# A change to a kernel

A Trainium2 kernel in raw Bass. Each change is traced through the code before it is run; then its result is given, and at the end why.

## The inputs

From the reference program:

~~~python
kernel_name = 'mk_xattn_ffn_d2_seqx_r8_65f710'
~~~

The reference program's inputs, by name, type and shape:

~~~text
x: float32 [64, 128, 128]
ctx_1024: float32 [64, 77, 128]
L0_xattn_Wq: float32 [128, 128]
L0_xattn_bq: float32 [128]
L0_xattn_Wk: float32 [128, 128]
L0_xattn_bk: float32 [128]
L0_xattn_Wv: float32 [128, 128]
L0_xattn_bv: float32 [128]
L0_xattn_Wo: float32 [128, 128]
L0_xattn_bo: float32 [128]
L0_ffn_norm1_w: float32 [128]
L0_ffn_norm2_w: float32 [128]
L0_ffn_Wq: float32 [128, 128]
L0_ffn_Wdkv: float32 [64, 128]
L0_ffn_Wuk: float32 [128, 64]
L0_ffn_Wuv: float32 [128, 64]
L0_ffn_Wo: float32 [128, 128]
L0_ffn_ln_g: float32 [64]
L0_ffn_ln_b: float32 [64]
L0_ffn_gate_w: float32 [4, 128]
L0_ffn_gate_b: float32 [4]
L0_ffn_W1: float32 [4, 512, 128]
L0_ffn_b1: float32 [4, 512]
L0_ffn_W2: float32 [4, 128, 512]
L0_ffn_b2: float32 [4, 128]
L1_xattn_Wq: float32 [128, 512]
L1_xattn_Wk: float32 [128, 512]
L1_xattn_Wv: float32 [128, 512]
L1_xattn_Wo: float32 [512, 128]
L1_xattn_bo: float32 [128]
L1_ffn_router_w: float32 [8, 128]
L1_ffn_expert_w1: float32 [8, 512, 128]
L1_ffn_expert_w2: float32 [8, 128, 512]
~~~

## The kernel

This version passes the check below. Parts that the changes do not touch are left out, as marked.

~~~python
import numpy as np
from contextlib import ExitStack
import concourse.bass as bass
from concourse import mybir
F32 = mybir.dt.float32
F16 = mybir.dt.float16
BF16 = mybir.dt.bfloat16
U16 = mybir.dt.uint16
I32 = mybir.dt.int32
ALU = mybir.AluOpType
ACT = mybir.ActivationFunctionType
AX = mybir.AxisListType
P = 128
D = 128
NB = 64
KC = 77
GB = 4
NG = NB // GB
TG = GB * P
# ... lines 20 to 31 left out
SPLIT_COLS = [
    ("ctx", NB * KC),
# ... lines 34 to 51 left out
def lin(g, mult, add=0):
    i, c = g
    return mult * c + add if i is None else i * (2 * mult) + (mult * c + add)
def shift(g, by):
    return g[0], g[1] + by
def is_first(g):
    return g[0] is None and g[1] == 0
def wait(engine, semaphore, value):
    if isinstance(value, int) and value <= 0:
        return
    engine.wait_ge(semaphore, value)
def settle(engine, c):
    engine.sem_inc(c["passed"], 1)
def pair(g):
    return g[0], g[1] // 2
def lin2(h, mult, add=0):
    i, k = h
    return mult * k + add if i is None else i * mult + (mult * k + add)
# ... lines 70 to 77 left out
class Parts:
    def __init__(self, hi, lo):
        self.hi, self.lo = hi, lo
    def of(self, name, start, width, rows=P):
        a = OFF[name] + start
        return self.hi[:rows, bass.ds(a, width)], self.lo[:rows, bass.ds(a, width)]
def product(pe, out, left, right, first=True, last=True, check=True):
# ... lines 85 to 89 left out
def load_and_split(nc, c, src, pairs):
    n, STAGES = NSPLIT // CH, 4
    hi, lo = c["parts"].hi, c["parts"].lo
    with ExitStack() as ctx:
# ... lines 94 to 107 left out
        def _(act):
            for k in range(n):
                act.wait_ge(loaded[k % STAGES], 16 * (k // STAGES + 1))
                act.activation(hi[:, k * CH:(k + 1) * CH], stage[:, k % STAGES, :], ACT.Copy).then_inc(hi_done, 1)
        @block.vector
        def _(dve):
            dve.memset(c["Ks"][:].bitcast(F32), 0.0).then_inc(zeroed, 1)
            dve.memset(c["ng"][:].bitcast(F32), 0.0).then_inc(zeroed, 1)
            for k in range(n):
                dve.wait_ge(hi_done, k + 1)
                dve.tensor_tensor(lo[:, k * CH:(k + 1) * CH], stage[:, k % STAGES, :], hi[:, k * CH:(k + 1) * CH],
# ... lines 119 to 124 left out
def narrow_attention(nc, c, X, Y, latent):
# ... lines 126 to 130 left out
    with ExitStack() as ctx:
# ... lines 132 to 178 left out
        oh_done, ol_done, wo_ready, res_done = sem("oh_done"), sem("ol_done"), sem("wo_ready"), sem("res_done")
# ... lines 180 to 195 left out
        def slot(b, half, g, nxt, nxt2):
            what = slots.get((b, half))
            if what in ("x", "lat", "latT"):
                return (what, shift(g, 2), 2) if nxt2 else (None, None, 0)
            return (what, shift(g, 1), 1) if what and nxt else (None, None, 0)
# ... lines 201 to 203 left out
        def earlier(g, b, by):
            if b >= by:
                return g, b - by
            return None if is_first(g) else (shift(g, -1), b - by + GB)
# ... lines 208 to 233 left out
        def _(pe):
            pe.wait_ge(zeroed, 3)
            def project(what, g, p):
# ... lines 237 to 242 left out
                elif what in ("q", "qs"):
                    wait(pe, evac, use(g, "x") + 1)
                    mm = product(pe, pP[:, :TG], W.of(f"{tag}_{what}", 0, D), (xh[:], xl[:]))
                elif what in ("k", "ks") and not latent:
                    mm = product(pe, pP[:, :GB * KC], W.of("a_k", 0, D), W.of("ctx", lin(g, GB * KC), GB * KC))
                elif what in ("k", "ks"):
                    pe.wait_ge(lat_lo, lin(g, 1, 1))
                    mm = product(pe, pP[:, :TG], W.of(f"m_{what}", 0, D, LAT), (lh[:], ll[:]))
                elif what == "v":
# ... lines 252 to 258 left out
                elif what == "lat":
# ... lines 260 to 263 left out
                elif what == "latT":
# ... lines 265 to 268 left out
            def maxima(p, b, half, g):
                wait(pe, m_max, lin(g, 2 * GB, 2 * b + half))
                if b == 0 and half == 0:
                    stacked(pe, shift(g, 1))
# ... lines 273 to 321 left out
            def turn_heads(g, b):
                pe.wait_ge(os_kept, lin(g, GB, b + 1))
                wait(pe, res_done, lin(g, GB, b))
# ... lines 325 to 346 left out
            def step(g, p, b, nxt, nxt2):
                gn, pn, bn = (g, p, b + 1) if b < GB - 1 else (shift(g, 1), 1 - p, 0)
                gp, pp, bp = (g, p, b - 1) if b else (shift(g, -1), 1 - p, GB - 1)
                more = nxt or b < GB - 1
                before = b > 0 or not is_first(g)
                two = earlier(g, b, 2)
                max_transpose(g, p, b)
                what, gw, far = slot(b, 0, g, nxt, nxt2)
# ... lines 355 to 363 left out
                if before:
# ... lines 365 to 367 left out
                what, gw, far = slot(b, 1, g, nxt, nxt2)
# ... lines 369 to 371 left out
                if before:
# ... lines 373 to 383 left out
        def _(act):
            def part(what, g):
# ... lines 386 to 392 left out
                elif what in ("q", "k") and not latent:
# ... lines 394 to 397 left out
                elif what in ("qs", "ks"):
# ... lines 399 to 402 left out
                elif what == "latT":
# ... lines 404 to 437 left out
            def step(g, p, b, nxt, nxt2):
                one, two = earlier(g, b, 1), earlier(g, b, 2)
                what, gw, far = slot(b, 0, g, nxt, nxt2)
# ... lines 441 to 447 left out
                if latent and b == 1 and nxt2:
                    squares(shift(g, 2))
                what, gw, far = slot(b, 1, g, nxt, nxt2)
# ... lines 451 to 463 left out
        def _(dve):
# ... lines 465 to 483 left out
            def rms_rows(g):
                dve.wait_ge(ms_done, lin(g, 1, 1))
                if not is_first(g):
# ... lines 487 to 490 left out
            def part(what, g, p):
# ... lines 492 to 499 left out
                elif what in ("q", "k") and not latent:
                    hi, lo, n = (qh, ql, TG) if what == "q" else (kh, kl, GB * KC)
                    dve.wait_ge(hi_made, hi_count(g, what))
                    dve.scalar_tensor_tensor(lo[:, :n], pP[:, :n], SM("b" + what), hi[:, :n], ALU.add,
                                             ALU.subtract).then_inc(evac, 1)
                elif what in ("q", "qs", "k", "ks"):
# ... lines 506 to 513 left out
                elif what == "v":
# ... lines 515 to 520 left out
                elif what == "lat":
# ... lines 522 to 533 left out
                elif what == "latT":
# ... lines 535 to 571 left out
            def residual(g, b):
# ... lines 573 to 575 left out
                dve.tensor_tensor(R[:, n, :], pO[:, :D].rearrange("p (o d) -> p o d", o=1), R[:, n, :],
                                  ALU.add).then_inc(res_done, 1)
# ... lines 578 to 592 left out
            def step(g, p, b, nxt, nxt2):
                gn, pn, bn = (g, p, b + 1) if b < GB - 1 else (shift(g, 1), 1 - p, 0)
                gp, pp, bp = (g, p, b - 1) if b else (shift(g, -1), 1 - p, GB - 1)
                more = nxt or b < GB - 1
                before = b > 0 or not is_first(g)
                two = earlier(g, b, 2)
                keep_max(g, b)
                what, gw, far = slot(b, 0, g, nxt, nxt2)
                if what:
                    part(what, gw, (p + far) % 2)
# ... lines 603 to 608 left out
                if b == 0 and nxt2:
                    norm_stats(shift(g, 2))
                if b == 1 and nxt2:
                    norm_rows(shift(g, 2))
                if latent and b == 2 and nxt2:
                    rms_rows(shift(g, 2))
# ... lines 615 to 617 left out
                what, gw, far = slot(b, 1, g, nxt, nxt2)
                if what:
                    part(what, gw, (p + far) % 2)
                if before:
# ... lines 622 to 631 left out
        def _(pool):
# ... lines 633 to 653 left out
            def rope(what, g):
                if what in ("qs", "ks"):
                    k = 0 if what == "qs" else 1
                    hi, lo = (qh, ql) if what == "qs" else (kh, kl)
# ... lines 658 to 662 left out
                    pool.tensor_tensor(lo[:], t1[:, k, :], hi[:], ALU.subtract).then_inc(rope_lo, 1)
                elif what == "latT":
# ... lines 665 to 667 left out
                elif what == "lat":
# ... lines 669 to 675 left out
            def step(g, p, b, nxt, nxt2):
                if b == 0 and nxt2:
                    rows(shift(g, 2))
                for half_ in (0, 1):
                    what, gw, far = slot(b, half_, g, nxt, nxt2)
                    if what:
                        rope(what, gw)
                if b == 1 and nxt2:
                    squares(shift(g, 2))
# ... lines 685 to 687 left out
            else:
                rows((None, 0))
                rows((None, 1))
                def ahead(g, p, nxt, nxt2):
                    if nxt2:
                        rows(shift(g, 2))
                groups(pool, ahead)
        @block.sync
        def _(sp):
# ... lines 697 to 700 left out
            def step(g, p, b, nxt, nxt2):
                if b == 0 and nxt:
                    stack(sp, shift(g, 1), 1 - p, "q")
                    stack(sp, shift(g, 1), 1 - p, "k")
# ... lines 705 to 707 left out
CAP = NB * P + TS
RING = 8
BS = 8
KEEP = 3
NSUP = NB // BS
NOWHERE = 1 << 20
def tile_count(choices, experts):
    return (choices * NB * P + experts * (TS - 1)) // TS
class Routing:
    def __init__(self, nc, c, ctx, second, X, S):
# ... lines 718 to 721 left out
        E, NR = self.E, self.NR
# ... lines 723 to 737 left out
        self.chosen, self.either = sb("chosen", [P, 2 * GB, NR, E], F16), sb("either", [P, 2 * GB, E], F16)
# ... lines 739 to 743 left out
        self.lo_made, self.scored, self.kept, self.own = sem("lo_made"), sem("scored"), sem("kept"), sem("own")
        self.differed, self.exp_done, self.shared = sem("differed"), sem("exp_done"), sem("shared")
        self.ranked, self.placed, self.indexed = sem("ranked"), sem("placed"), sem("indexed")
# ... lines 747 to 750 left out
    def free_rows(self, engine, g):
        i, r = g
        before = 16 * GB * self.NR
        wait(engine, self.sent[r % 4], before * (r // 4) if i is None else i * (before // 2) + before * (r // 4))
# ... lines 755 to 760 left out
    def turn(self, pe, g, bank, part):
        n = GB // self.parts
        pe.wait_ge(self.rows, lin(g, GB, n * (part + 1)))
        for b in range(n):
            mm = pe.transpose(bank[:, b * P:(b + 1) * P], self.R[:, g[1] % 4, n * part + b, 0, 0:D],
                              self.c["ident"][:])
        mm.then_inc(self.turned, 1)
    def score(self, pe, g, bank):
# ... lines 769 to 779 left out
        mm.then_inc(self.scored, 1)
    def rank(self, pe, h, bank):
        E, n = self.E, 2 * GB
        out, total = bank[:, 0:n * E].rearrange("p (b e) -> p b e", e=E), bank[:, n * E:n * E + E]
        pe.wait_ge(self.shared, lin2(h, 1, 1))
        pe.matmul(out, self.earlier[:], self.either[:], start=True, stop=False, skip_group_check=True)
        for b in range(n - 1):
            pe.matmul(out[:, b + 1:, :], self.ones16[:], self.either[:, b:b + 1, :].to_broadcast([P, n - 1 - b, E]),
                      start=False, stop=b == n - 2, skip_group_check=True)
        for b in range(n):
            mm = pe.matmul(total, self.ones16[:], self.either[:, b, :], start=False, stop=b == n - 1,
                           skip_group_check=True)
        mm.then_inc(self.ranked, 1)
# ... lines 793 to 809 left out
    def hi(self, act, g, bank, part):
        n = TG // self.parts
        act.wait_ge(self.turned, lin(g, self.parts, part + 1))
        wait(act, self.scored, lin(g, 1, 0))
        scale = {} if self.second else {"scale": self.c["small"]("n2")}
        act.activation(self.XH[:, n * part:n * part + n], bank[:, 0:n], ACT.Copy, **scale).then_inc(self.hi_made, 1)
# ... lines 816 to 829 left out
    def lo(self, dve, g, bank, part):
        n = TG // self.parts
        s = slice(n * part, n * part + n)
        dve.wait_ge(self.hi_made, lin(g, self.parts, part + 1))
        if self.second:
            dve.tensor_tensor(self.XL[:, s], bank[:, 0:n], self.XH[:, s], ALU.subtract).then_inc(self.lo_made, 1)
        else:
            dve.scalar_tensor_tensor(self.XL[:, s], bank[:, 0:n], self.c["small"]("n2"), self.XH[:, s], ALU.mult,
                                     ALU.subtract).then_inc(self.lo_made, 1)
    def after(self, dve, h, n, instruction):
        instruction.then_inc(self.own, 1)
        dve.wait_ge(self.own, lin2(h, self.OWN, n))
# ... lines 842 to 845 left out
        self.after(dve, h, n, dve.tensor_reduce(out=value[:], in_=logits[:], op=ALU.max, axis=AX.X))
# ... lines 847 to 851 left out
    def keep(self, dve, g, bank):
        E, first = self.E, (g[1] % 2) * GB
        dve.wait_ge(self.scored, lin(g, 1, 1))
        dve.tensor_copy(self.logits[:, first:first + GB],
                        bank[:, first * E:(first + GB) * E].rearrange("p (t e) -> p t e", e=E)).then_inc(self.kept, 1)
    def pick(self, dve, h):
        logits, chosen = self.logits, self.chosen
        dve.wait_ge(self.kept, lin2(h, 2, 2))
        self.first_max(dve, h, 1, self.v1, chosen[:, :, 0, :])
        if self.second:
            self.after(dve, h, 6, dve.scalar_tensor_tensor(logits[:], chosen[:, :, 0, :], -3.0e38, logits[:], ALU.mult,
                                                           ALU.add))
            self.first_max(dve, h, 7, self.v2, chosen[:, :, 1, :])
            dve.tensor_tensor(self.d1[:], self.v2[:], self.v1[:], ALU.subtract).then_inc(self.differed, 1)
            dve.tensor_tensor(self.either[:], chosen[:, :, 0, :], chosen[:, :, 1, :], ALU.add).then_inc(self.shared, 1)
        else:
            dve.tensor_copy(self.either[:], chosen[:, :, 0, :]).then_inc(self.shared, 1)
    def weigh(self, dve, h):
        slot = self.pair_rows(h)
        first = lambda r: slot[:, :, r, D + 1:D + 2].rearrange("p b o -> p (b o)")
        dve.wait_ge(self.exp_done, lin2(h, 1, 1))
        self.after(dve, h, 16, dve.tensor_scalar(self.v1[:], self.d2[:], 1.0, None, ALU.add))
        self.after(dve, h, 17, dve.reciprocal(first(0), self.v1[:]))
        dve.tensor_tensor(first(1), first(0), self.d2[:], ALU.mult).then_inc(self.weighed, 1)
    def stand(self, dve, h, bank):
        E, NR, n = self.E, self.NR, 12 if self.second else 6
        running, blocks = self.c["running"], 2 * GB
        dve.wait_ge(self.ranked, lin2(h, 1, 1))
        self.after(dve, h, n, dve.tensor_tensor(
            self.place[:, :, 0, :], bank[:, 0:blocks * E].rearrange("p (b e) -> p b e", e=E),
            running[:, :, :E].to_broadcast([P, blocks, E]), ALU.add))
        dve.tensor_tensor(running[:, 0, :E], running[:, 0, :E], bank[:, blocks * E:blocks * E + E],
                          ALU.add).then_inc(self.placed, 1)
        dve.wait_ge(self.placed, lin2(h, 1, 1))
        self.after(dve, h, n + 1, dve.tensor_tensor(self.spot[:], self.place[:].to_broadcast([P, blocks, NR, E]),
                                                    self.chosen[:], ALU.mult))
        self.after(dve, h, n + 2, dve.tensor_reduce(out=self.slots[:], in_=self.spot[:], op=ALU.add, axis=AX.X))
        ids = self.pair_rows(h)[:, :, :, D:D + 1].rearrange("p b r o -> p b (r o)").bitcast(I32)
        dve.tensor_copy(ids, self.ids[:].rearrange("p (b r) -> p b r", r=NR))
        self.after(dve, h, n + 3, dve.tensor_scalar(self.ids[:], self.ids[:], blocks * P * NR, None, ALU.add))
        dve.tensor_copy(self.index[:, h[1] % 2], self.slots[:]).then_inc(self.indexed, 1)
# ... lines 893 to 901 left out
    def exponent(self, pool, h):
        pool.wait_ge(self.differed, lin2(h, 1, 1))
        pool.tensor_tensor(self.d2[:], self.c["euler"][:, 0:2 * GB], self.d1[:], ALU.pow).then_inc(self.exp_done, 1)
# ... lines 905 to 907 left out
    def send(self, pool, h, first, count):
        q = h[1] % 2
        pool.wait_ge(self.indexed, lin2(h, 1, 1))
        if self.second:
            pool.wait_ge(self.weighed, lin2(h, 1, 1))
            pool.wait_ge(self.copied, lin2(h, 2, 2))
        settle(pool, self.c)
        for n in range(first, first + count):
            b, r = n // self.NR, n % self.NR
            slot = 2 * q + b // GB
            pool.indirect_dma_start(
                out=self.rows_dram, out_offset=bass.IndirectOffsetOnAxis(ap=self.index[:, q, b, r:r + 1], axis=0),
                in_=self.R[:, slot, b % GB, r, :], in_offset=None).then_inc(self.sent[slot], 16)
# ... lines 921 to 923 left out
class Tables:
    def __init__(self, nc, c, ctx, second, spare):
        self.c = c
        self.E, NR = (E1, 2) if second else (E0, 1)
        self.K, M = tile_count(NR, self.E), NB * P // TS
# ... lines 929 to 954 left out
    def count(self, dve):
        E, K, M = self.E, self.K, NB * P // TS
# ... lines 957 to 997 left out
def wide_attention(nc, c, X, late, late_hi, late_lo):
    CL = NLATE // NG
    W = c["parts"]
    HB = WH_ // 2
    with ExitStack() as ctx:
# ... lines 1003 to 1008 left out
        route = Routing(nc, c, ctx, True, X, X)
# ... lines 1010 to 1025 left out
        pO, pP, pY, pR = pb("pO", [P, HB, P]), pb("pP", [P, 512]), pb("pY", [P, 512]), pb("pR", [P, 512])
        experts_bank = pY[:, 2 * D:]
        zeroed, x_norm, ln_st, ln_agg, ln_rstd = (sem("zeroed"), sem("x_norm"), sem("ln_st"), sem("ln_agg"),
                                                  sem("ln_rstd"))
        own, used, hi_made, evac = sem("own"), sem("used"), sem("hi_made"), sem("evac")
        x_turned, x_hi, x_lo = sem("x_turned"), sem("x_hi"), sem("x_lo")
        v_ready, v_kept = sem("v_ready"), sem("v_kept")
        s_ready, m_max, neg, exp_done = sem("s_ready"), sem("m_max"), sem("neg"), sem("exp_done")
        rec_done, shared, w_turned, w_kept = sem("rec_done"), sem("shared"), sem("w_turned"), sem("w_kept")
        pv_ready, oh_done, ol_done, wo_ready, res_done = (sem("pv_ready"), sem("oh_done"), sem("ol_done"),
                                                          sem("wo_ready"), sem("res_done"))
        block = ctx.enter_context(nc.Block())
        def use(g, what, b=0):
            return lin(g, 2 * GB, 2 * b + int(what == "k"))
        def earlier(g, b, by):
            if b >= by:
# ... lines 1042 to 1052 stand in the diff
            finish()
        LAST, BEFORE = (None, NG - 1), (None, NG - 2)
        ENDING, END = pair((None, NG - 3)), pair(LAST)
        @block.tensor
        def _(pe):
            def project(what, g, b):
                wait(pe, evac, use(g, what, b))
                if what == "q":
                    pe.wait_ge(x_lo, lin(g, 1, 1))
                    mm = product(pe, pP[:, :TG], W.of("w_q", b * P, P), (xh[:], xl[:]))
                else:
                    mm = product(pe, pP[:, :GB * KC], W.of("w_k", b * P, P), W.of("ctx", lin(g, GB * KC), GB * KC))
                mm.then_inc(used, 1)
            def turn_rows(g):
                pe.wait_ge(x_norm, lin(g, GB, GB))
                for t in range(GB):
                    mm = pe.transpose(pR[:, t * P:(t + 1) * P], xn[:, t, :], c["ident"][:])
                mm.then_inc(x_turned, 1)
            def project_values(g, b):
                wait(pe, v_kept, lin(g, GB, b))
                scored = routed(g)[1]
                if b == 0:
                    pe.wait_ge(x_lo, NG if g[0] is None and g[1] >= NG - 2 else lin(g, 1, 2))
                elif b == 1 and scored:
                    pe.wait_ge(route.lo_made, lin(scored, 1, 1))
                product(pe, pR[:KC, :], W.of("ctx", lin(g, GB * KC, b * KC), KC),
# ... lines 1079 to 1107 left out
            def project_output(g, b):
                pe.wait_ge(oh_done, lin(g, GB, b + 1))
                pe.wait_ge(ol_done, lin(g, GB, b + 1))
                wait(pe, res_done, lin(g, GB, b))
                settle(pe, c)
                for k in range(HB):
                    product(pe, pY[:, :D], (oh[:, b % 2, k, :], ol[:, b % 2, k, :]), W.of("w_o", k * D, D),
                            first=k == 0, last=False)
                bh, bl = W.of("w_bo", 0, D)
                pe.matmul(pY[:, :D], c["row0"][:], bh, start=False, stop=False)
                pe.matmul(pY[:, :D], c["row0"][:], bl, start=False, stop=True).then_inc(wo_ready, 1)
            def begin():
                turn_rows((None, 0))
                for b in range(HB):
                    project("q", (None, 0), b)
                    project("k", (None, 0), b)
# ... lines 1124 to 1145 stand in the diff
                    project("q", shift(g, 1), b)
                if three:
                    wait(pe, res_done, lin(three[0], GB, three[1]))
                    routing(g, b)
                    project_output(*three)
                if one:
                    turn_weights(*one)
# ... lines 1153 to 1167 stand in the diff
                project_output(LAST, GB - 2)
                values(LAST, GB - 1)
                pe.wait_ge(v_kept, NB)
# ... lines 1171 to 1176 stand in the diff
                route.score(pe, LAST, experts_bank)
                pe.wait_ge(route.kept, lin(LAST, 1, 1))
                route.rank(pe, END, experts_bank)
            walk(pe, begin, step, finish)
        @block.scalar
        def _(act):
            def part(what, g, p, b):
                act.wait_ge(used, use(g, what, b) + 1)
                if what == "q":
                    act.activation(Qh[:, p, b, :], pP[:, :TG], ACT.Copy).then_inc(hi_made, 1)
                else:
                    act.activation(Kh[:, p, b, :], pP[:, :GB * KC], ACT.Copy).then_inc(hi_made, 1)
            def rows_hi(g):
                act.wait_ge(x_turned, lin(g, 1, 1))
                act.activation(xh[:], pR[:, :TG], ACT.Copy).then_inc(x_hi, 1)
            def keep_values(g, b):
                act.wait_ge(v_ready, lin(g, GB, b + 1))
                wait(act, pv_ready, lin(g, GB, b - GB + 1))
                act.activation(V[:KC, b].rearrange("k h d -> k (h d)"), pR[:KC, :], ACT.Copy).then_inc(v_kept, 1)
# ... lines 1196 to 1203 left out
                ac.then_inc(exp_done, 1)
            def keep_weights(g, b):
                act.wait_ge(w_turned, lin(g, GB, b + 1))
                wait(act, pv_ready, lin(g, GB, b - 1))
                act.activation(PT[:KC, b % 2], pW[:KC], ACT.Copy).then_inc(w_kept, 1)
            def output_hi(g, b):
                act.wait_ge(pv_ready, lin(g, GB, b + 1))
                wait(act, wo_ready, lin(g, GB, b - 1))
                act.activation(oh[:, b % 2], pO[:], ACT.Copy).then_inc(oh_done, 1)
            def begin():
                rows_hi((None, 0))
                for b in range(HB):
                    part("q", (None, 0), 0, b)
                    part("k", (None, 0), 0, b)
# ... lines 1218 to 1238 stand in the diff
                output_hi(LAST, GB - 2)
                keep_weights(LAST, GB - 1)
                output_hi(LAST, GB - 1)
                route.hi(act, BEFORE, pR, 0)
                route.double(act, BEFORE)
                route.hi(act, LAST, pR, 0)
                route.double(act, LAST)
                tables.fill(act, 1)
            walk(act, begin, step, finish)
        @block.vector
        def _(dve):
            def norm_stats(g, start=0, count=GB):
                for b in range(start, start + count):
                    dve.bn_stats(stats[:, b, :], X[:, bass.ds(lin(g, GB, b), 1), :]).then_inc(ln_st, 1)
                for b in range(start, start + count):
# ... lines 1254 to 1256 left out
            def norm_rows(g, start=0, count=GB):
                dve.wait_ge(ln_rstd, lin(g, 1, 1))
                if not is_first(g):
                    dve.wait_ge(x_turned, lin(g, 1, 0))
                for b in range(start, start + count):
# ... lines 1262 to 1269 left out
            def rows_lo(g):
                dve.wait_ge(x_hi, lin(g, 1, 1))
                dve.tensor_tensor(xl[:], pR[:, :TG], xh[:], ALU.subtract).then_inc(x_lo, 1)
# ... lines 1273 to 1284 left out
            def residual(g, b):
                n = bass.ds(lin(g, GB, b), 1)
                dve.wait_ge(wo_ready, lin(g, GB, b + 1))
                dve.tensor_tensor(X[:, n, :], pY[:, :D].rearrange("p (o d) -> p o d", o=1), X[:, n, :],
                                  ALU.add).then_inc(res_done, 1)
            def begin():
                norm_stats((None, 0))
                norm_rows((None, 0))
                rows_lo((None, 0))
                norm_stats((None, 1))
                norm_rows((None, 1))
                for b in range(HB):
                    part("q", (None, 0), 0, b)
                    part("k", (None, 0), 0, b)
                rows_lo((None, 1))
# ... lines 1300 to 1307 stand in the diff
                    part("q", shift(g, 1), 1 - p, b)
                if three:
                    residual(*three)
                if b == 0 and nxt2:
# ... lines 1312 to 1343 stand in the diff
                settle(dve, c)
                route.statistics(dve, LAST)
                route.keep(dve, BEFORE, experts_bank)
                route.norm(dve, LAST)
                route.lo(dve, LAST, pR, 0)
                route.keep(dve, LAST, experts_bank)
                route.pick(dve, END)
                route.stand(dve, END, experts_bank)
                route.weigh(dve, END)
                tables.count(dve)
            walk(dve, begin, step, finish)
        @block.gpsimd
        def _(pool):
# ... lines 1357 to 1362 left out
                pool.tensor_tensor(rstd[:], var[:], c["mhalf"][:, 0:GB], ALU.pow).then_inc(ln_rstd, 1)
            def split_late(g):
                cols = bass.ds(lin(g, CL), CL)
                pool.wait_ge(late_loaded, lin(g, 16, 16))
                pool.tensor_tensor(late_hi[:, cols], stage[:], c["zero"][:].to_broadcast([P, CL]),
                                   ALU.add).then_inc(late_hi_done, 1)
                pool.wait_ge(late_hi_done, lin(g, 1, 1))
                pool.tensor_tensor(late_lo[:, cols], stage[:], late_hi[:, cols],
                                   ALU.subtract).then_inc(late_lo_done, 1)
            def share(g, b):
                pool.wait_ge(rec_done, lin(g, GB, b + 1))
                pool.tensor_tensor(weights[:, b % 2], weights[:, b % 2],
                                   rec[:, b % 2].rearrange("p (h o) -> p h o", o=1).to_broadcast([P, WH_, KC]),
# ... lines 1376 to 1397 stand in the diff
                tables.clear(pool)
# ... lines 1399 to 1407 stand in the diff
                pool.wait_ge(late_lo_done, NG)
            walk(pool, begin, step, finish)
        @block.sync
        def _(sp):
            def load_late(g, p, nxt, nxt2):
                wait(sp, late_lo_done, lin(g, 1, 0))
                sp.dma_start(stage[:], late[:, bass.ds(lin(g, CL), CL)]).then_inc(late_loaded, 16)
            route.bring(sp)
            tables.bring(sp)
            groups(sp, load_late, 4)
            sp.wait_ge(late_loaded, 16 * NG)
            tables.fill(sp, 0)
def mixture(nc, c, X, S, second, parts, out=None):
    W, SM = c["parts"], c["small"]
    E = E1 if second else E0
    NR = 2 if second else 1
# ... lines 1424 to 1426 left out
    M = NB * P // TS
    GS = BS // GB
    rows_dram, back = c[f"{tag}_rows"], c[f"{tag}_back"]
    with ExitStack() as ctx:
# ... lines 1431 to 1448 left out
        chosen, either = sb("chosen", [P, BS, NR, E], F16), sb("either", [P, BS, E], F16)
# ... lines 1450 to 1471 left out
        turned, hi_made, lo_made, scored = sem("turned"), sem("hi_made"), sem("lo_made"), sem("scored")
        own, differed, exp_done, kept = sem("own"), sem("differed"), sem("exp_done"), sem("kept")
        shared, ranked, placed, indexed = sem("shared"), sem("ranked"), sem("placed"), sem("indexed")
# ... lines 1475 to 1479 left out
        up, hi, full, lo, down, scaled = (sem(k) for k in ("up", "hi", "full", "lo", "down", "scaled"))
        fetched, summed, stored = [sem(f"fetched{k}") for k in range(4)], sem("summed"), sem("stored")
        block = ctx.enter_context(nc.Block())
        def at(k, mult=1, add=0):
            i, r = k
            return mult * r + add if i is None else i * (RING * mult) + (mult * r + add)
        def later(k, by):
            return k[0], k[1] + by
        def turns(k, mult=1, add=0):
            i, r = k
            return mult * (r // RING) + add if i is None else i * mult + (mult * (r // RING) + add)
        def tiles(engine, body, bring=None):
            whole = K // RING
            def some(i, first, count):
                more = min(count + 1, K - first) if i is None else count + 1
                values = entries(engine, bring, (i, first), more) if bring is not None else None
                for n in range(count):
                    k = (i, first + n)
                    nxt, nxt2 = (True, True) if i is not None else (first + n + 1 < K, first + n + 2 < K)
# ... lines 1499 to 1504 left out
        def entries(engine, tensor, k, count):
            src = tensor[0:1, k[1]:k[1] + count] if k[0] is None else tensor[0:1, bass.ds(at(k), count)]
            _, values = nc.values_load_multi_w_load_instructions(
                src, engines=[engine.engine], min_val=0, max_val=(E - 1 if tensor is which_i else E * CAP),
                skip_runtime_bounds_check_because="the tables are held to this range where they are made")
# ... lines 1510 to 1517 left out
        def _(pe):
            def turn(g):
                pe.wait_ge(rows, GB * (g + 1))
                wait(pe, lo_made, g - 1)
                s, at_ = slot(g)
                for b in range(GB):
                    mm = pe.transpose(pX[:, g % 2, b * P:(b + 1) * P], R[:, s, at_.start + b, 0, 0:D], c["ident"][:])
                mm.then_inc(turned, 1)
            def score(g):
# ... lines 1527 to 1538 left out
                mm.then_inc(scored, 1)
            def rank(s):
                pe.wait_ge(shared, s + 1)
                wait(pe, placed, s)
                out_ = pL[:, 1, 0:BS * E].rearrange("p (b e) -> p b e", e=E)
                pe.matmul(out_, earlier[:], either[:], start=True, stop=False, skip_group_check=True)
                pe.matmul(out_, ones16[:], carry[:].rearrange("p (o e) -> p o e", o=1).to_broadcast([P, BS, E]),
                          start=False, stop=False, skip_group_check=True)
                for b in range(BS - 1):
                    mm = pe.matmul(out_[:, b + 1:, :], ones16[:],
                                   either[:, b:b + 1, :].to_broadcast([P, BS - 1 - b, E]),
                                   start=False, stop=b == BS - 2, skip_group_check=True)
                mm.then_inc(ranked, 1)
# ... lines 1552 to 1558 left out
            def raise_(k, half, e):
                pe.wait_ge(t_lo, at(k, 1, 1))
                wait(pe, lo, at(k, 2, half - 3))
# ... lines 1562 to 1567 left out
            def lower(k, half, e):
                pe.wait_ge(lo, at(k, 2, half + 1))
# ... lines 1570 to 1584 left out
            turn(0)
            for g in range(NG):
                if g + 1 < NG:
                    turn(g + 1)
                score(g)
                if g % GS == 0 and g:
                    rank(g // GS - 1)
            rank(NSUP - 1)
            pe.wait_ge(shared, NSUP + 1)
            pe.wait_ge(placed, NSUP)
# ... lines 1595 to 1612 left out
        def _(act):
# ... lines 1614 to 1619 left out
            def split(g):
# ... lines 1621 to 1625 left out
                wait(act, scored, g - 1)
# ... lines 1627 to 1647 left out
            def unit(k, half, e):
# ... lines 1649 to 1652 left out
                if second:
                    act.activation(gh[:, u], pU[:, u], ACT.Gelu).then_inc(hi, 1)
                else:
# ... lines 1656 to 1658 left out
                    ac.then_inc(hi, 1)
                wait(act, lo, at(k, 2, half - 1))
# ... lines 1661 to 1684 left out
        def _(pool):
# ... lines 1686 to 1694 left out
            def exponent(s):
                pool.wait_ge(differed, s + 1)
                pool.tensor_tensor(d2[:], c["euler"][:, 0:BS], d1[:], ALU.pow).then_inc(exp_done, 1)
            def send(s, part):
                if part == 0:
                    pool.wait_ge(indexed, s + 1)
                    if second:
                        pool.wait_ge(copied, GS * (s + 1))
                    settle(pool, c)
                for b in range(part * GB, (part + 1) * GB):
                    for r in range(NR):
                        pool.indirect_dma_start(
                            out=rows_dram, out_offset=bass.IndirectOffsetOnAxis(ap=index[:, s % KEEP, b, r:r + 1], axis=0),
                            in_=R[:, s % KEEP, b, r, :], in_offset=None).then_inc(sent[s % KEEP], 16)
# ... lines 1709 to 1714 left out
            for g in range(NG):
                if g + 2 < NG:
                    roots(g + 2)
                if g >= GS:
                    send(g // GS - 1, g % GS)
                if second and g % GS == GS - 1:
                    exponent(g // GS)
            for part in range(GS):
                send(NSUP - 1, part)
            def give_back(k, e, en, nxt, nxt2):
# ... lines 1725 to 1727 left out
                for s in range(SUB):
                    pool.indirect_dma_start(
                        out=back, out_offset=bass.IndirectOffsetOnAxis(ap=G[:, r, s, D:D + 1].bitcast(I32), axis=0),
                        in_=out_rows[:, r, s, :], in_offset=None, bounds_check=NB * P * NR - 1,
# ... lines 1732 to 1734 left out
        def _(dve):
# ... lines 1736 to 1773 left out
                then(dve.tensor_tensor(marked[:], marked[:], c["first"][:, :, :E].to_broadcast([P, BS, E]), ALU.mult))
                then(dve.tensor_reduce(out=d2[:], in_=marked[:], op=ALU.max, axis=AX.X))
                then(dve.tensor_tensor(onehot, marked[:], over(d2), ALU.is_equal))
            def pick(s):
                slot_ = R[:, s % KEEP]
                dve.wait_ge(scored, GS * (s + 1))
                dve.tensor_copy(logits[:], pL[:, 0, :BS * E].rearrange("p (t e) -> p t e", e=E)).then_inc(kept, 1)
                dve.wait_ge(kept, s + 1)
                first_max(v1, chosen[:, :, 0, :])
                dve.tensor_scalar(slot_[:, :, :, D:D + 1].rearrange("p b r o -> p b (r o)").bitcast(I32), ids[:],
                                  s * BS * P * NR, None, ALU.add)
                if second:
                    then(dve.scalar_tensor_tensor(logits[:], chosen[:, :, 0, :], -3.0e38, logits[:], ALU.mult, ALU.add))
                    first_max(v2, chosen[:, :, 1, :])
                    dve.tensor_tensor(d1[:], v2[:], v1[:], ALU.subtract).then_inc(differed, 1)
                    dve.tensor_tensor(either[:], chosen[:, :, 0, :], chosen[:, :, 1, :], ALU.add).then_inc(shared, 1)
                else:
                    dve.tensor_copy(either[:], chosen[:, :, 0, :]).then_inc(shared, 1)
# ... lines 1792 to 1801 left out
            def stand(s):
                dve.wait_ge(ranked, s + 1)
                dve.tensor_tensor(place[:], pL[:, 1, 0:BS * E].rearrange("p (b e) -> p b e", e=E),
                                  base8[:, :, :E].to_broadcast([P, BS, E]), ALU.add).then_inc(placed, 1)
                dve.wait_ge(placed, s + 1)
                then(dve.tensor_tensor(carry[:], carry[:], group_sum[:], ALU.add))
                for r in range(NR):
                    then(dve.tensor_tensor(spot[:], place[:], chosen[:, :, r, :], ALU.mult))
                    then(dve.tensor_reduce(out=slots[:, :, r], in_=spot[:], op=ALU.add, axis=AX.X))
                dve.tensor_copy(index[:, s % KEEP], slots[:]).then_inc(indexed, 1)
# ... lines 1812 to 1845 left out
            def rest(k, half):
# ... lines 1847 to 1850 left out
                dve.tensor_tensor(gl[:, u], g32[:, half], gh[:, u], ALU.subtract).then_inc(lo, 1)
# ... lines 1852 to 1862 left out
            def before_(k):
                if k[0] is None and k[1] == 0:
# ... lines 1865 to 1878 left out
            for g in range(NG):
# ... lines 1880 to 1888 left out
                elif g:
                    stand(g // GS - 1)
            stand(NSUP - 1)
# ... lines 1892 to 1930 left out
def experts(nc, c, X, second, parts, out=None):
    W, SM = c["parts"], c["small"]
    E = E1 if second else E0
    NR = 2 if second else 1
    tag = "e1" if second else "e0"
    K = tile_count(NR, E)
    M = NB * P // TS
    rows_dram, back = c[f"{tag}_rows"], c[f"{tag}_back"]
    with ExitStack() as ctx:
# ... lines 1940 to 1954 left out
        up, hi, full, lo, down, scaled = (sem(k) for k in ("up", "hi", "full", "lo", "down", "scaled"))
        fetched, summed, stored = [sem(f"fetched{k}") for k in range(4)], sem("summed"), sem("stored")
        block = ctx.enter_context(nc.Block())
        def at(k, mult=1, add=0):
            i, r = k
            return mult * r + add if i is None else i * (RING * mult) + (mult * r + add)
        def later(k, by):
            return k[0], k[1] + by
        def turns(k, mult=1, add=0):
            i, r = k
            return mult * (r // RING) + add if i is None else i * mult + (mult * (r // RING) + add)
        def tiles(engine, body, bring=None):
            whole = K // RING
            def some(i, first, count):
                more = min(count + 1, K - first) if i is None else count + 1
                values = entries(engine, bring, (i, first), more) if bring is not None else None
                for n in range(count):
                    k = (i, first + n)
                    nxt, nxt2 = (True, True) if i is not None else (first + n + 1 < K, first + n + 2 < K)
# ... lines 1974 to 1979 left out
        def entries(engine, tensor, k, count):
            src = tensor[0:1, k[1]:k[1] + count] if k[0] is None else tensor[0:1, bass.ds(at(k), count)]
            _, values = nc.values_load_multi_w_load_instructions(
                src, engines=[engine.engine], min_val=0, max_val=(E - 1 if tensor is c["which"] else E * CAP),
                skip_runtime_bounds_check_because="the tables are held to this range where they are made")
# ... lines 1985 to 1989 left out
        def _(pe):
# ... lines 1991 to 1997 left out
            def raise_(k, half, e):
                pe.wait_ge(t_lo, at(k, 1, 1))
                wait(pe, lo, at(k, 2, half - 3))
# ... lines 2001 to 2006 left out
            def lower(k, half, e):
                pe.wait_ge(lo, at(k, 2, half + 1))
# ... lines 2009 to 2039 left out
        def _(act):
# ... lines 2041 to 2046 left out
            def unit(k, half, e):
# ... lines 2048 to 2051 left out
                if second:
                    act.activation(gh[:, u], pU[:, u], ACT.Gelu).then_inc(hi, 1)
                else:
# ... lines 2055 to 2057 left out
                    ac.then_inc(hi, 1)
                wait(act, lo, at(k, 2, half - 1))
# ... lines 2060 to 2083 left out
        def _(pool):
            def give_back(k, e, en, nxt, nxt2):
# ... lines 2086 to 2088 left out
                for s in range(SUB):
                    pool.indirect_dma_start(
                        out=back, out_offset=bass.IndirectOffsetOnAxis(ap=G[:, r, s, D:D + 1].bitcast(I32), axis=0),
                        in_=out_rows[:, r, s, :], in_offset=None, bounds_check=NB * P * NR - 1,
# ... lines 2093 to 2095 left out
        def _(dve):
# ... lines 2097 to 2104 left out
            def rest(k, half):
# ... lines 2106 to 2109 left out
                dve.tensor_tensor(gl[:, u], g32[:, half], gh[:, u], ALU.subtract).then_inc(lo, 1)
# ... lines 2111 to 2121 left out
            def before_(k):
                if k[0] is None and k[1] == 0:
# ... lines 2124 to 2157 left out
def build(nc, ins, out):
    ctx = ExitStack()
    with ctx:
        def sb(name, shape, dt):
            return ctx.enter_context(nc.sbuf_tensor(name, shape, dt))
        X = sb("X", [P, NB, D], F32)
        YW = sb("YW", [P, NB * D], F32)
        Y = YW[:].rearrange("p (n d) -> p n d", n=NB)
# ... lines 2166 to 2179 left out
        for tag, count, choices in (("e0", E0, 1), ("e1", E1, 2)):
            c[f"{tag}_rows"] = nc.dram_tensor(f"{tag}_rows", (count * CAP + TS, ROW), F32, kind="Internal").ap()
            c[f"{tag}_back"] = nc.dram_tensor(f"{tag}_back", (NB * P * choices, D), F32, kind="Internal").ap()
# ... lines 2183 to 2202 left out
def shape_constants():
# ... lines 2204 to 2230 left out
    return {"ident": np.eye(P, dtype=f), "ident16": np.eye(P, dtype=np.float16), "pickM": twice(pickM), "pickS": twice(pickS),
# ... lines 2232 to 2243 left out
            "steps": across(np.arange(NB * P // TS, dtype=f)[None, :] * TS),
# ... lines 2245 to 2290 left out
~~~

## The check

Each version is built for the chip and then run in the instruction-level simulator with its race detector on. The run must end, and the outputs must be finite and agree with the reference within bounds. A version can fail by a data race, a semaphore race, a deadlock, NaN or inf, wrong values, a read of memory that it has not written, or a refusal by the build. The simulator fills memory that was never written with NaN and refuses most reads of bytes that still belong to an earlier tile.

## Change 1, to the kernel above

~~~diff
--- before.py
+++ after.py
@@ -1042,11 +1042,12 @@
                 return g, b - by
             return None if is_first(g) else (shift(g, -1), b - by + GB)
         def routed(g):
-            made, scored = [None if g[0] is None and g[1] < by else shift(g, -by) for by in (1, 2)]
-            return made, scored, pair(scored) if scored and g[1] % 2 else None
+            made, scored, before = [None if g[0] is None and g[1] < by else shift(g, -by) for by in (1, 2, 3)]
+            odd = g[1] % 2
+            return made, scored, pair(scored) if scored and odd else None, pair(before) if before and not odd else None
         def leaving(g, b):
-            far, first = (3, 2 + 2 * b) if g[1] % 2 == 0 else (4, 10 + 2 * b) if b < GB - 1 else (2, 0)
-            return (None, 0) if g[0] is None and g[1] < far else (pair(shift(g, -far)), first)
+            far, first, count = (4, 8 + 2 * b, 2) if g[1] % 2 else (3,) + ((0, 0), (0, 2), (2, 3), (5, 3))[b]
+            return (None, 0, 0) if g[0] is None and g[1] < far else (pair(shift(g, -far)), first, count)
         def walk(engine, begin, step, finish):
             begin()
             groups(engine, lambda g, p, nxt, nxt2: [step(g, p, b, nxt, nxt2) for b in range(GB)], 4)
@@ -1124,22 +1125,29 @@
                 pe.wait_ge(x_lo, 1)
                 turn_rows((None, 1))
             def routing(g, b):
-                made, scored, chosen = routed(g)
-                if b == 1 and scored:
+                made, scored, chosen, ranked = routed(g)
+                if b == 0 and ranked:
+                    route.rank(pe, ranked, experts_bank)
+                elif b == 1 and ranked:
+                    pe.wait_ge(route.placed, lin2(ranked, 1, 1))
+                    settle(pe, c)
+                elif b == 2 and scored:
                     route.score(pe, scored, experts_bank)
-                elif b == 2 and scored:
+                elif b == 3 and scored:
                     pe.wait_ge(route.kept, lin(scored, 1, 1))
-                    if chosen:
-                        route.rank(pe, chosen, experts_bank)
-                    else:
-                        settle(pe, c)
-                elif b == 3 and chosen:
-                    pe.wait_ge(route.placed, lin2(chosen, 1, 1))
                     settle(pe, c)
             def step(g, p, b, nxt, nxt2):
                 one, two, three = earlier(g, b, 1), earlier(g, b, 2), earlier(g, b, 3)
                 scored = routed(g)[1]
                 scores(g, p, b)
+                if b == 0 and nxt and not is_first(g):
+                    pe.wait_ge(v_kept, lin(g, GB, 0))
+                    settle(pe, c)
+                    turn_rows(shift(g, 1))
+                if b == 1 and scored:
+                    pe.wait_ge(v_kept, lin(g, GB, 1))
+                    settle(pe, c)
+                    route.turn(pe, scored, pR, 0)
                 if two:
                     values(*two)
                 if nxt:
@@ -1153,15 +1161,9 @@
                 project_values(g, b)
                 if nxt:
                     project("k", shift(g, 1), b)
-                if b == GB - 1 and nxt2:
-                    pe.wait_ge(v_kept, lin(g, GB, b + 1))
-                    settle(pe, c)
-                    turn_rows(shift(g, 2))
-                if b == 0 and scored:
-                    pe.wait_ge(v_kept, lin(g, GB, b + 1))
-                    settle(pe, c)
-                    route.turn(pe, scored, pR, 0)
             def finish():
+                wait(pe, res_done, NB - 3)
+                route.rank(pe, ENDING, experts_bank)
                 project_output(LAST, GB - 3)
                 values(LAST, GB - 2)
                 turn_weights(LAST, GB - 1)
@@ -1171,6 +1173,7 @@
                 route.turn(pe, BEFORE, pR, 0)
                 project_output(LAST, GB - 1)
                 pe.wait_ge(res_done, NB)
+                pe.wait_ge(route.placed, lin2(ENDING, 1, 1))
                 route.score(pe, BEFORE, experts_bank)
                 route.turn(pe, LAST, pR, 0)
                 pe.wait_ge(route.kept, lin(BEFORE, 1, 1))
@@ -1218,21 +1221,21 @@
                 rows_hi((None, 1))
             def step(g, p, b, nxt, nxt2):
                 one, two = earlier(g, b, 1), earlier(g, b, 2)
-                made, scored, chosen = routed(g)
+                made, scored, chosen, ranked = routed(g)
+                if b == 0 and nxt and not is_first(g):
+                    rows_hi(shift(g, 1))
+                if b == 1 and scored:
+                    route.hi(act, scored, pR, 0)
                 if two:
                     output_hi(*two)
                 if nxt:
                     part("q", shift(g, 1), 1 - p, b)
                 exps(g, b)
+                keep_values(g, b)
                 if one:
                     keep_weights(*one)
-                keep_values(g, b)
                 if nxt:
                     part("k", shift(g, 1), 1 - p, b)
-                if b == 0 and scored:
-                    route.hi(act, scored, pR, 0)
-                if b == GB - 1 and nxt2:
-                    rows_hi(shift(g, 2))
                 if b == 0 and scored:
                     route.double(act, scored)
             def finish():
@@ -1300,8 +1303,12 @@
                 dve.wait_ge(route.brought, 16 * len(route.tables))
             def step(g, p, b, nxt, nxt2):
                 two, three = earlier(g, b, 2), earlier(g, b, 3)
-                made, scored, chosen = routed(g)
+                made, scored, chosen, ranked = routed(g)
                 take_max(g, b)
+                if b == 0 and nxt and not is_first(g):
+                    rows_lo(shift(g, 1))
+                if b == 1 and scored:
+                    route.lo(dve, scored, pR, 0)
                 if two:
                     output_lo(*two)
                 if nxt:
@@ -1312,32 +1319,30 @@
                     norm_stats(shift(g, 2))
                 elif b < GB - 1 and nxt2:
                     norm_rows(shift(g, 2), 2 * (b - 1), 2)
-                if b == 1 and scored:
+                if b == 0 and ranked:
+                    route.stand(dve, ranked, experts_bank)
+                if b == 1 and ranked:
+                    route.weigh(dve, ranked)
+                if b == 2 and scored:
                     route.keep(dve, scored, experts_bank)
-                if b == 1 and chosen:
+                if b == 3 and chosen:
                     route.pick(dve, chosen)
-                if b == 2 and chosen:
-                    route.stand(dve, chosen, experts_bank)
                 if b == 2 and made:
                     dve.wait_ge(res_done, lin(g, GB, 0))
                     settle(dve, c)
                     route.statistics(dve, made)
-                if b == 3 and chosen:
-                    route.weigh(dve, chosen)
                 if b == 3 and made:
                     route.norm(dve, made)
                 invert(g, b)
                 if nxt:
                     part("k", shift(g, 1), 1 - p, b)
-                if b == 0 and scored:
-                    route.lo(dve, scored, pR, 0)
-                if b == GB - 1 and nxt2:
-                    rows_lo(shift(g, 2))
             def finish():
                 residual(LAST, GB - 3)
                 output_lo(LAST, GB - 2)
                 residual(LAST, GB - 2)
                 output_lo(LAST, GB - 1)
+                route.stand(dve, ENDING, experts_bank)
+                route.weigh(dve, ENDING)
                 route.lo(dve, BEFORE, pR, 0)
                 residual(LAST, GB - 1)
                 dve.wait_ge(res_done, NB)
@@ -1376,22 +1381,20 @@
                                    ALU.mult).then_inc(shared, 1)
             def step(g, p, b, nxt, nxt2):
                 one = earlier(g, b, 1)
-                made, scored, chosen = routed(g)
-                away, first = leaving(g, b)
+                made, scored, chosen, ranked = routed(g)
+                away, first, count = leaving(g, b)
                 if one:
                     share(*one)
-                if away and b < GB - 1:
-                    route.send(pool, away, first, 2)
+                if b == 0 and ranked:
+                    route.exponent(pool, ranked)
+                if count:
+                    route.send(pool, away, first, count)
                 if b == 1 and nxt2:
                     rows(shift(g, 2))
-                if b == 2 and chosen:
-                    route.exponent(pool, chosen)
                 if b == 2:
                     split_late(g)
                 if b == 3 and made:
                     route.roots(pool, made)
-                if away and b == GB - 1:
-                    route.send(pool, away, first, 2)
             def begin():
                 rows((None, 0))
                 route.clear(pool)
@@ -1399,9 +1402,10 @@
                 rows((None, 1))
             def finish():
                 share(LAST, GB - 1)
-                route.send(pool, ENDING, 2, 6)
+                route.exponent(pool, ENDING)
+                route.send(pool, ENDING, 0, 4)
                 route.roots(pool, LAST)
-                route.send(pool, ENDING, 8, 8)
+                route.send(pool, ENDING, 4, 12)
                 route.exponent(pool, END)
                 route.send(pool, END, 0, 16)
                 route.all_sent(pool)
~~~

### Trace

1. Hunks in order.
 - `routed`: gains a fourth value, `ranked` = pair(g-3) for even g.
 - `leaving`: returns a count. Even g sends pair(g-3) at b=1, 2, 3; odd g sends two per step from pair(g-4).
 - PE `routing`: rank at b=0, placed wait at b=1, score at b=2, kept wait at b=3, all on `experts_bank` in `pY`.
 - PE `step`: `turn_rows` (now g+1) and `route.turn` move to the front of b=0 and b=1, in `pR`.
 - PE `finish`: rank of ENDING and a placed wait are added.
 - ACT: `rows_hi` and `route.hi` move forward; `keep_values` goes before `keep_weights`.
 - DVE: `rows_lo` and `route.lo` move forward. `stand` is at even b=0, `weigh` at even b=1, `keep` at b=2, `pick` at odd b=3.
 - Pool: `exponent` at even b=0, then `send`, then `rows`; `finish` sends 4 and 12.

2. Indices. The first pair is picked at g=3, b=3 (scored = 1, pair 0). At g=4, `before` = 1, so `ranked` = pair 0. At g=2, `before` is None because 2 < 3. Even sends are n = 0-1, 2-4, 5-7; odd sends are 8-9, 10-11, 12-13, 14-15. Sixteen rows, each sent once.

3. Bank `pY`: can `stand` read while `project_output` writes the same bank? At b=0 PE waits `res_done`, ranks, then runs `project_output(*three)`. DVE runs `residual(*three)`, which waits `wo_ready`, before `stand`. PE's next write to `pY` is at b=1, behind `pe.wait_ge(route.placed, lin2(ranked, 1, 1))`. By the same pattern, score at b=2 is followed by `keep` after `residual`, and b=3 waits `route.kept`. The Trainium skill says two engines on one bank and quadrant collide; these waits keep them apart.

4. Bank `pR` at g=1, b=0. `pe.wait_ge(v_kept, lin(g, GB, 0))` asks for 4, so ACT has read all four of group 0's values. `turn_rows(2)` then waits for `x_norm` of group 2, made at g=0, b=1 and 2. `project("q", 2, 0)` waits `x_lo` >= 3, and `project_values(1, 0)` waits `lin(g, 1, 2)` = 3, so the transposed rows have been read before `pR` is reused. At b=1 `route.turn` waits `v_kept` 4g+1, and `project_values(g, 1)` waits `lo_made`. Ordered by those waits.

5. `xh` overwritten by `rows_hi(2)` while PE still reads group 1's? `x_turned` is raised after the q products of group 1 in PE order, and matmuls complete in program order. `norm_rows(g+2)` waits `x_turned` >= g+2, met by `turn_rows(g+1)` at b=0 of g, ahead of b=1. Closed.

6. ACT's `keep_values` before `keep_weights`: does PE need `w_kept` of the same step before `project_values`? In the step `turn_weights(*one)` precedes `project_values(g, b)`, and the `values(*two)` of this step concern weights kept a step earlier. The body of `turn_weights` is left out; no cycle appears in the printed lines.

7. The `own` counts. `pick` of pair 0 ends before `stand` (12 to 15) and `weigh` (16, 17); the next `pick` is at g=5, b=3. The order of numbers on DVE is unchanged. `either` is rewritten only after `stand` has waited `ranked`.

8. Pool at g=4. At b=0, `share(*one)` runs, then `exponent` of pair 0 waits `differed` >= 1, which `pick` raised at g=3, b=3; `exp_done` becomes 1. The count at b=0 is 0. At b=1, `share(*one)` runs, then count is 2, so `route.send(pool, pair 0, 0, 2)` is issued before `if b == 1 and nxt2: rows(shift(g, 2))`.

9. What does that send wait for? `route` is built with second = True, so it executes `pool.wait_ge(self.weighed, lin2(h, 1, 1))`, that is `weighed` >= 1 for pair 0. The only printed increment is the last line of `weigh`, once per pair. Before g=4 no `weigh` has been issued, so `weighed` is 0.

10. Where does DVE issue `weigh` for pair 0? At g=4, b=1, by `if b == 1 and ranked: route.weigh(dve, ranked)`. Ahead of it in the same step stands `elif b < GB - 1 and nxt2: norm_rows(shift(g, 2), 2 * (b - 1), 2)`. With b=1 and nxt2 true (group 6 exists), this is `norm_rows` of group 6, whose first line is `dve.wait_ge(ln_rstd, lin(g, 1, 1))`: `ln_rstd` >= 7.

11. Who raises `ln_rstd` to 7? The increment is on Pool's `pow` into `rstd`, printed immediately before `split_late`; the `def` line above it is left out. Its callers fit `rows`: begin calls `rows` for groups 0 and 1, and each group g calls `rows` for g+2 at b=1. After begin and groups 0 to 3, `ln_rstd` is 6. The seventh increment is from `rows` of group 6, which sits on Pool behind the send of step 8.

12. Close or follow: can either side proceed? Pool is blocked on `weighed` >= 1 and cannot reach `rows` of group 6. DVE is blocked on `ln_rstd` >= 7 and cannot reach `weigh`. Each engine takes its own instructions in order, so nothing behind a wait can pass it. In the earlier version the weights of a pair were made at b=3 of the odd group, and its first send came at the end of that odd b=3 step (far 2), after that group's `rows`. The even b=0 send then found `weighed` already raised, so no such cycle existed.

13. Does any schedule avoid it? Both waits are unconditional at group 4 and both increments lie behind the other's wait. The remaining engines then stall too: DVE never makes `x_norm` for group 6.

14. Remaining place, `finish`: Pool's exponent of ENDING and `send(…, 0, 4)` wait on DVE's `stand` and `weigh` of ENDING, which precede `route.lo`. No cycle is visible there, though it is not reached.

15. Weighing: the bank and buffer moves are closed by `placed`, `kept`, `v_kept`, `x_lo` and `lo_made`. The Pool/DVE cycle at group 4, b=1 is certain on every schedule, and no earlier fault was found in groups 0 to 3. The forecast is a deadlock.

Verdict before the run: it deadlocks (chance of passing: 3 in 100).

### Result

The version deadlocked.

~~~text
DeadlockException: Deadlock detected!
simulate(): machine quiescent with 6 timeline(s) still parked — deadlock:
  Core 0: DVE waits for PL, PL waits for DVE.
  The program has branches, so an instruction said to be still to come may never run.
  Core 0: DVE is stuck at I-25548 (EventSemaphore, just before kernel.py:1265): w_ln_rstd (Sem183) is 6 and must be >= 7. PL I-27058 (TensorTensor, kernel.py:1368) would add 1, but comes 11 instructions after I-35037, where PL is stuck; 5 more instructions would add to it.
  Core 0: PL is stuck at I-35037 (FusedRegOps, just before kernel.py:918): re1_weighed (Sem163) is 0 and must be >= 1. DVE I-25560 (TensorTensor, kernel.py:875) would add 1, but comes 7 instructions after I-25548, where DVE is stuck; 5 more instructions would add to it.
  Core 0: PE is stuck at I-20595 (EventSemaphore, just before kernel.py:87): w_evac (Sem187) is 43 and must be >= 44. DVE I-25427 (TensorTensor, kernel.py:1270) adds 1 on each pass of its loop, and DVE is stuck in that loop at I-25548; 55 more instructions would add to it.
  Core 0: SP is stuck at I-35049 (FusedRegOps, just before kernel.py:1418): w_late_lo_done (Sem172) is 4 and must be >= 5. PL I-27091 (TensorTensor, kernel.py:1375) would add 1, but comes 27 instructions after I-35037, where PL is stuck; 7 more instructions would add to it.
  Core 0: ACT is stuck at I-23998 (Activation, kernel.py:1189): w_used (Sem185) is 44 and must be >= 45. PE I-20372 (Matmult, kernel.py:89) adds 1 on each pass of its loop, and PE is stuck in that loop at I-20595; 55 more instructions would add to it.
~~~

## Trying a fix

Steps 9 to 12 found this cycle: Pool stands at `re1_weighed` 0 of 1 in the send at group 4, `b == 1`, ahead of `rows(shift(g, 2))`; DVE stands at `w_ln_rstd` 6 of 7, ahead of `weigh`. Putting `rows` first frees DVE. Separately, `finish` needs `placed` before the last `project_output`.

~~~diff
--- before.py
+++ after.py
@@ -1172,7 +1172,7 @@
                 pe.wait_ge(v_kept, NB)
                 route.turn(pe, BEFORE, pR, 0)
+                pe.wait_ge(route.placed, lin2(ENDING, 1, 1))
                 project_output(LAST, GB - 1)
                 pe.wait_ge(res_done, NB)
-                pe.wait_ge(route.placed, lin2(ENDING, 1, 1))
                 route.score(pe, BEFORE, experts_bank)
                 route.turn(pe, LAST, pR, 0)
@@ -1388,8 +1388,8 @@
                 if b == 0 and ranked:
                     route.exponent(pool, ranked)
+                if b == 1 and nxt2:
+                    rows(shift(g, 2))
                 if count:
                     route.send(pool, away, first, count)
-                if b == 1 and nxt2:
-                    rows(shift(g, 2))
                 if b == 2:
                     split_late(g)
~~~

Pool raises `ln_rstd` before it waits for `weighed`, so DVE passes `norm_rows` and reaches `weigh`; its `exp_done` was raised at b=0. In `finish`, `stand` follows `output_lo(LAST, GB - 1)`, whose inputs PE has already made, so the earlier `placed` wait closes no cycle and keeps the last write to `pY` behind the reads by `stand`. The risk left is a race in left-out bodies such as `double`, which the deadlock hid. Chance of passing: 82 in 100.

The patched version passed the check.

The pass confirms that `rows` ahead of the send opens the cycle. No run tested the `placed` hunk alone, so its need is not proven. The patch, not run on a chip, cures the deadlock and keeps the change. That the earlier `placed` wait closes no cycle rests partly on the left-out body of `output_lo`; the pass bears it out. The forecast's "the last write to `pY`" should read "the last `project_output`": `route.score(pe, BEFORE, experts_bank)` and others write that bank later, and they too stand behind the wait.

## Why change 1 failed

The rule comes from the code and the message: an engine does not pass its own unmet wait, and here each missing increment lies behind one. Before the change, `weigh` ran at b=3 of the odd group, so the even group's send ahead of `rows` found its count met.

`finish` needs a second rule: a reader and a writer on different engines that touch one bank and quadrant need an order between them, here a wait. The slice `experts_bank` lies in `pY`, so here in `finish` PE's `project_output(LAST, GB - 1)` has to wait for `placed`, which `stand` raises with its last read of that slice.

The waits of the cycle are real semaphore waits in in-order streams, so a chip would hang too (not run).

The trace in hindsight. Steps 8 to 12 decided it. Step 11 placed the `pow` in `rows` with its `def` left out; the message confirms that Pool raises `ln_rstd` there, behind the send.

Step 15 is false: "the bank and buffer moves are closed by `placed`". In `finish` of the failing version, PE waits for `placed` only after `project_output(LAST, GB - 1)`, whose own waits are met once `output_lo(LAST, GB - 1)` is done, ahead of `stand` on DVE. That write to `pY` is unordered with the reads by `stand`. Step 14 looked there only for a cycle. Step 14 is also wrong that the exponent of ENDING waits on `stand` and `weigh`: `exponent` waits on `differed`, raised by `pick`, and `weigh` waits on it through `exp_done`; only the send waits on `indexed` and `weighed`.

This likely bank conflict never showed in a run, since the deadlock came first; the patched version orders it by the earlier `placed` wait.

To carry over. When a producer such as `weigh` is moved to a later step, list every wait ahead of it on its engine and check that no needed increment is queued behind the consumer's new wait. Check the unrolled tail's bank waits separately from the loop's.
